# A change to a kernel

A Trainium2 kernel in raw Bass. Each change is traced through the code before it is run; then its result is given, and at the end why.

## The inputs

The reference program's inputs, by name, type and shape:

~~~text
x: float32 [16, 512, 256]
ctx_768: float32 [16, 1601, 192]
L0_xattn_Wq: float32 [256, 256]
L0_xattn_Wk: float32 [192, 256]
L0_xattn_Wv: float32 [192, 256]
L0_xattn_Wo: float32 [256, 256]
L0_xattn_bo: float32 [256]
L0_ffn_w_gate: float32 [704, 256]
L0_ffn_w_up: float32 [704, 256]
L0_ffn_w_down: float32 [256, 704]
~~~

## The kernel

This version passes the check below. Parts that the changes do not touch are left out, as marked.

~~~python
from contextlib import ExitStack
# ... lines 2 to 8 stand in the diff
AX_X = mybir.AxisListType.X
P = 128
HEADS, HEAD_DIM = 16, 16
PER_GROUP = 4
PHASES = HEADS // PER_GROUP
D = HEADS * HEAD_DIM
NQ = 512
QT = NQ // P
# ... lines 17 to 25 stand in the diff
EXPONENT_BITS = 0x7F800000
PIECES = 4
POST_AT = [
    [3, 8, 10, 11, 15, 16, 18, 21, 24, 25, 26, 29, 29, 34],
    [24, 28, 30, 34, 36, 36, 38, 38, 41, 42, 45, 50, 52, 53],
# ... lines 31 to 48 left out
    half = 2 * key_tiles
    at = {}
# ... lines 51 to 97 left out
        for h, event in zip(PRE_AT, pre, strict=True):
# ... lines 99 to 106 left out
        self.heads_T = heads_T
        self.stats, self.mean_var, self.rstd = stats, mean_var, rstd
        self.xq, self.xq_grid, self.xq_small, self.xq_T = xq, xq_grid, xq_small, xq_T
        self.h, self.h_grid, self.h_small, self.h_T = h, h_grid, h_small, h_T
def build(nc, x, ctx_768, Wq, Wk, Wv, Wo, bo, w_gate, w_up, w_down, out):
    B = x.shape[0]
    NK, C = ctx_768.shape[1:]
    F = w_gate.shape[0]
    KEY_TILES = -(-NK // P)
    TAIL = NK - (KEY_TILES - 1) * P
    C1 = C - P
    FT = -(-F // P)
    FTAIL = F - (FT - 1) * P
    STEPS = PHASES * KEY_TILES
    KW = NK + NK % 2
    V1 = HEAD_DIM + 1
    assert B % 2 == 0 and B >= 4 and D == 2 * P and KEY_TILES == 13 and FT == 6
    def key_rows(m):
        return P if m < KEY_TILES - 1 else TAIL
    def chunk(c):
# ... lines 127 to 133 stand in the diff
    gate_w = [min(GW, F - j * GW) for j in range(-(-F // GW))]
    EVENTS = {kind: events(kind, KEY_TILES, len(gate_w)) for kind in ("first", "middle", "last", "tail")}
    PROLOGUE = [("load_ctx", 0), ("load_k",), ("load_x",), ("load_ctx", 1), ("load_q",), ("load_v",), ("load_o",),
                ("ctx_T", 0, 0), ("ctx_T", 0, 1), ("load_ctx", 2), ("ln1_stats",),
                ("ctx_T", 1, 0), ("ctx_T", 1, 1), ("load_ctx", 3), ("ln1_apply",),
                ("k_proj", 0, 0), ("ctx_T", 2, 0), ("ctx_T", 2, 1), ("k_proj", 0, 1), ("x_T", 0), ("x_T", 1),
                ("k_proj", 0, 2), ("ctx_T", 3, 0), ("ctx_T", 3, 1), ("q_proj", 0), ("k_proj", 0, 3)]
    assert CHUNKS == 4
    PROLOGUE += ([("stack", 0, j) for j in range(PER_GROUP)] + [("stack", 1, 0)] + [("bias",), ("q_proj", 1)]
                 + [("k_proj", 1, c) for c in range(CHUNKS)] + [("v_proj", n) for n in range(7)])
    EARLY = len(PROLOGUE) - 10
    def split_number(kind, event):
        name, half = event[:2]
        e = [("q_proj", half)] + [("k_proj", half, c) for c in range(CHUNKS)]
        if kind == "start":
            e = [e for e in PROLOGUE if e[0] in ("q_proj", "k_proj") and e[1] == half]
        return (CHUNKS + 1) * half + e.index(event)
# ... lines 151 to 156 left out
    R_START, R_FIRST, R_BODY = (len(ROUND[k]) for k in ("start", "first", "middle"))
    PIECE_RING, SCORE_RING = 3, 2
# ... lines 159 to 164 left out
        return event[0] in ("x_T", "ctx_T", "xq_T", "h_T", "w_T", "heads_out", "heads_T", "maxima", "bias")
# ... lines 166 to 178 left out
    def sequence(kind):
# ... lines 180 to 217 left out
        for g in range(PHASES):
# ... lines 219 to 234 left out
            for m, fill in enumerate(steps):
                upto = round(NPIECE * sum(window[:m + 1]) / sum(window)) if sum(window) else 0
                items = [(SCORE_PLACE[j], ("scores", g * KEY_TILES + m, j)) for j in range(PER_GROUP)]
                items += [((i + PIECE_SHIFT) / (upto - n), ("piece", (g + 1) % PHASES, n + i)) for i in range(upto - n)]
                total, done = sum(c for c, _ in fill) or 1, 0
                for c, item in fill:
                    items.append(((done + c / 2) / total, item))
                    done += c
                seq += [item for _, item in sorted(items, key=lambda t: t[0])]
# ... lines 244 to 251 stand in the diff
    def later(batch, n):
        return batch[0], batch[1] + n
    def at_start(batch):
        return batch[0] is None and batch[1] == 0
    def index(batch):
        return count(batch, 1, 0)
# ... lines 258 to 266 left out
        batch, k = round_number(kind, batch, event)
# ... lines 268 to 275 left out
    ctx = ExitStack()
    with ctx:
        def sb(name, shape, dt):
            return ctx.enter_context(nc.sbuf_tensor(name, shape, dt))
        def ps(name, shape, dt):
# ... lines 281 to 297 stand in the diff
        wq_sb = sb("wq_sb", [P, 2, D], F32)
        wo_sb = sb("wo_sb", [P, 2, D], F32)
        wk_sb = sb("wk_sb", [P, 2, D], F32)
        wv_sb = sb("wv_sb", [P, 2, D], F32)
        x_in = sb("x_in", [P, QT, D], F32)
# ... lines 303 to 316 stand in the diff
        stats2 = sb("stats2", [P, 6], F32)
# ... lines 318 to 324 stand in the diff
        h = sb("h", [P, 2, F], F32)
# ... lines 326 to 335 stand in the diff
        zero = sb("zero", [P, 1], F32)
        piece_ps = ps("piece_ps", [P, PIECE_RING, 512], F32)
        score_ps = ps("score_ps", [P, SCORE_RING, 512], F32)
        out_ps = ps("out_ps", [P, 512], F32)
        work_ps = ps("work", [P, 2, 512], F32)
        work_filled = sem("work_filled")
        work_drained = [sem(f"work_drained{i}") for i in range(2)]
        scores_ready = sem("scores_ready")
        probs_ready = sem("probs_ready")
        pv_done = sem("pv_done")
        group_taken = sem("group_taken")
# ... lines 347 to 353 stand in the diff
        resid_ready = sem("resid_ready")
        ln2_step = sem("ln2_step")
        ln2_rstd = sem("ln2_rstd")
        xq_step = sem("xq_step")
        xq_round = sem("xq_round")
        tanh_ready = sem("tanh_ready")
        silu_step = sem("silu_step")
        inv_ready = sem("inv_ready")
        h_step = sem("h_step")
        h_round = sem("h_round")
# ... lines 364 to 369 stand in the diff
        o_loaded = sem("o_loaded")
        ident_ready = sem("ident_ready")
        x_loaded = sem("x_loaded")
        resid_loaded = sem("resid_loaded")
        ctx_loaded = [sem(f"ctx_loaded{i}") for i in range(2)]
        w_loaded = [sem(f"w_loaded{i}") for i in range(2)]
# ... lines 376 to 382 stand in the diff
            n = 1
            for size in shape:
                n *= size
            ap = ap[:, first:first + n]
            return ap if len(shape) == 1 else ap.rearrange("p (a b) -> p a b", a=shape[0])
        def quarter(kind, t):
# ... lines 389 to 405 stand in the diff
            return work_drained[work_bank(kind, batch, event)], bank_rounds(kind, batch, event) + 1
        def run(eng, body):
            body("first", (None, 0))
            with eng.Fori(0, (B - 2) // 2) as i:
                body("middle", (i, 1))
                body("middle", (i, 2))
            body("last", (None, B - 1))
            body("tail", (None, B))
# ... lines 414 to 422 left out
        out_rows = out.rearrange("b (p t) d -> b p t d", t=QT)
        def resid_batch(kind, batch):
            return later(batch, -1)
# ... lines 426 to 430 left out
        def _(sp):
            def load_192(to, w):
                sp.dma_start(to[:, 0, :], w[0:P, :]).then_inc(kv_loaded, 16)
                sp.dma_start(to[P - C1:P, 1, :], w[P:C, :]).then_inc(kv_loaded, 16)
# ... lines 435 to 445 left out
            def handle(kind, batch, event):
# ... lines 447 to 454 left out
                elif name == "load_o":
                    sp.dma_start(wo_sb[:], Wo.rearrange("(k p) n -> p k n", p=P)).then_inc(o_loaded, 16)
                    sp.dma_start(bias_row, bo.rearrange("(a d) -> a d", a=1)).then_inc(o_loaded, 16)
                elif name == "load_x":
                    body_before_done(kind, batch, ("x_T", 1))
                    sp.dma_start(x_in[:], x_rows[index(nxt)]).then_inc(x_loaded, 16)
                elif name == "load_ctx":
                    c = event[1]
                    a, w = chunk(c)
                    if c >= 2:
                        sp.wait_ge(work_filled, rounds_until(kind, batch, ("ctx_T", c - 2, 1)))
# ... lines 466 to 472 left out
                    else:
                        sp.dma_start(ctx_in[0:w, c % 2, 0, :], ctx_768[index(nxt), a:a + w, :]
                                     ).then_inc(ctx_loaded[c % 2], 16)
                elif name == "load_resid":
                    if kind != "first":
                        sp.wait_ge(*drained(kind, batch, ("out_proj", QT - 1)))
                    sp.dma_start(resid[:], x_rows[index(batch)]).then_inc(resid_loaded, 16)
                elif name == "stack":
                    g, j = event[1:]
                    par = g % 2
# ... lines 483 to 511 stand in the diff
                if kind == "first":
                    sp.wait_ge(work_filled, rounds_until("start", None, start_event))
                elif kind != "start":
                    sp.wait_ge(scores_ready, count(batch, NSCORES * PHASES, 0))
# ... lines 516 to 518 left out
            load_w(1)
            def body(kind, batch):
                for _, es in sorted(EVENTS[kind].items()):
                    for e in es:
# ... lines 523 to 529 stand in the diff
                name = event[0]
                if name == "q_proj":
                    return [("x_T", 0), ("x_T", 1)]
                if name == "k_proj":
                    return [("ctx_T", event[2], 0), ("ctx_T", event[2], 1)]
                if name == "out_proj":
                    return [("heads_T", event[1])]
                if name == "heads_T":
                    return [("heads_out", PHASES - 1)]
# ... lines 539 to 543 left out
            def open_round(kind, batch, event):
                rounds = [round_number(kind, batch, e) for e in operands(event)]
                last = {(n * R_BODY + k) % 2: ((reg, n), k + 1) for (reg, n), k in rounds}
                (reg, n), k = round_number(kind, batch, event)
                last[(n * R_BODY + k) % 2] = (reg, n), k - 1
                for bank, ((reg, n), k) in sorted(last.items()):
# ... lines 550 to 552 left out
            def fill(kind, batch, event, part):
                nxt = (None, 0) if kind == "start" else later(batch, 1)
                old = later(batch, -1)
                name = event[0]
                work = work_ps[:, work_bank(kind, batch, event), :]
                if part == 0:
# ... lines 559 to 566 stand in the diff
                    for t in range(QT):
                        last = pe.transpose(work[:, t * P:(t + 1) * P], x_in[:, t, k * P:(k + 1) * P], ident[:])
                elif name == "ctx_T":
                    c, of = event[1:]
                    if kind == "start" and (c, of) == (0, 0):
                        pe.wait_ge(ident_ready, 2)
                    pe.wait_ge(ctx_loaded[c % 2], count(nxt, 32, 16 * (c // 2 + 1)))
                    a, w = chunk(c)
                    lo = 0 if of == 0 else C - P
                    for t in range(-(-w // P)):
                        r = min(P, w - t * P)
                        last = pe.transpose(work[:, t * P:t * P + r], ctx_in[0:r, c % 2, t, lo:lo + P], ident[0:r, 0:r])
                elif name == "q_proj":
# ... lines 580 to 582 left out
                    last = pe.matmul(work[:], wq_sb[:, part, e * P:(e + 1) * P], x_T[:, part, :],
                                     start=(part == 0), stop=(part == 1))
                elif name == "k_proj":
# ... lines 586 to 589 left out
                    if part == 0:
                        last = pe.matmul(work[:, 0:w], wk_sb[:, 0, e * P:(e + 1) * P], ctx_T[:, 0, a:a + w], start=True, stop=False)
                    else:
                        last = pe.matmul(work[:, 0:w], wk_sb[P - C1:P, 1, e * P:(e + 1) * P], ctx_T[P - C1:P, 1, a:a + w], start=False, stop=True)
                elif name == "v_proj":
                    m, u = 2 * event[1] + part, part
                    if kind == "start" and m == 0:
                        pe.wait_ge(kv_loaded, 4 * 16)
                    r, a = key_rows(m), m * P
                    pe.matmul(work[0:r, u * D:(u + 1) * D], ctx_T[:, 0, a:a + r], wv_sb[:, 0, :], start=True, stop=False)
# ... lines 600 to 607 stand in the diff
                    for t in range(QT):
                        last = pe.transpose(work[:, t * P:(t + 1) * P], group_out[:, t * P:(t + 1) * P], ident[:])
                elif name == "heads_T":
                    for k in range(2):
                        last = pe.transpose(work[:, k * P:(k + 1) * P], heads[:, old[1] % 2, event[1], k * P:(k + 1) * P], ident[:])
                elif name == "out_proj":
                    for k in range(2):
                        last = pe.matmul(work[:, 0:D], quarter(kind, event[1]).heads_T[:, k, :], wo_sb[:, k, :], start=(k == 0), stop=(k == 1))
                elif name == "xq_T":
                    pe.wait_ge(xq_round, count(old, 3 * QT, 3 * (event[1] + 1)))
                    for k in range(2):
                        last = pe.transpose(work[:, k * P:(k + 1) * P], quarter(kind, event[1]).xq[:, k * P:(k + 1) * P], ident[:])
                elif name == "gate_up":
# ... lines 621 to 623 left out
                    for k in range(2):
                        last = pe.matmul(work[:, u * GW:u * GW + w], quarter(kind, t).xq_T[:, k, :], wgu_T[:, k, u, j * GW:j * GW + w],
                                         start=(k == 0), stop=(k == 1))
                elif name == "h_T":
                    t, of = event[1:]
                    pe.wait_ge(h_round, count(old, 3 * QT, 3 * (t + 1)))
# ... lines 630 to 632 left out
                elif name == "down":
                    for c in range(2 * part, 2 * part + 2):
                        n = P if c < FT - 1 else FTAIL
                        last = pe.matmul(work[:, 0:D], quarter(kind, event[1]).h_T[0:n, c, :], wd_T[0:n, c, :], start=(c == 0), stop=(c == FT - 1))
                elif name == "w_T":
                    i, of = event[1:]
                    pe.wait_ge(w_round, 3 * (i + 1))
                    if i < 6:
                        rows = P if i < FT - 1 else FTAIL
                        for u in range(4):
                            last = pe.transpose(work[:, u * P:u * P + rows], h[0:rows, i % 2, u * P:(u + 1) * P], ident[0:rows, 0:rows])
                    else:
                        for c in range(4 * of, min(4 * of + 4, FT)):
                            n = P if c < FT - 1 else FTAIL
                            last = pe.transpose(work[0:n, (c % 4) * P:(c % 4 + 1) * P], h[:, i % 2, c * P:c * P + n], ident[:])
                if part == len(round_parts(event)) - 1:
                    last.then_inc(work_filled, 1)
            def scores(batch, g, m, j):
# ... lines 651 to 662 stand in the diff
                if m == 0:
                    if g or not at_start(batch):
                        pe.wait_ge(group_taken, count(batch, PHASES, g))
                for j in range(PER_GROUP):
                    last = pe.matmul(out_ps[32 * j:32 * j + V1, :], v_ones[0:r, batch[1] % 2, m, PER_GROUP * g + j, :],
                                     probs[0:r, step % 2, j, :], start=(m == 0), stop=(m == KEY_TILES - 1))
                last.then_inc(pv_done, 1)
            def piece(batch, g, n):
                par = g % 2
                j, t, c = n // (QT * PIECES), n // PIECES % QT, n % PIECES
                if t == 0 and c == 0:
                    pe.wait_ge(k_stacked[par][j], count(batch, 2 * KSTACKED, KSTACKED * (g // 2 + 1)))
# ... lines 675 to 683 stand in the diff
                        fill(kind, batch, *item)
                    elif what == "scores":
                        scores(*at_step(batch, item[0]), item[1])
                    elif what == "weighted":
# ... lines 688 to 693 left out
        def _(act):
            def handle(kind, batch, event):
                nxt = (None, 0) if kind == "start" else later(batch, 1)
                old = later(batch, -1)
# ... lines 698 to 701 left out
                this_drained = work_drained[work_bank(kind, batch, event)]
                act.wait_ge(work_filled, rounds_until(kind, batch, event))
                if name == "bias":
                    act.copy(bias[:], work[:, 0:D]).then_inc(this_drained, 1)
                elif name == "x_T":
                    act.copy(x_T[:, event[1], :], work[:]).then_inc(this_drained, 1)
                elif name == "ctx_T":
                    c, part = event[1:]
                    a, w = chunk(c)
# ... lines 711 to 732 stand in the diff
                    act.copy(quarter(kind, event[1]).xq_T, work[:, 0:D].rearrange("p (k t) -> p k t", k=2)).then_inc(this_drained, 1)
                elif name == "gate_up":
                    t, j = event[1:]
                    w, n = gate_w[j], len(gate_w)
                    if n * t + j >= 2:
                        act.wait_ge(silu_step, count(old, n * QT, n * t + j))
                    act.activation(tanh_g[:, (n * t + j) % 2, 0:w], work[:, 0:w], ACT.Tanh, scale=0.5).then_inc(tanh_ready, 1)
                elif name in ("h_T", "w_T"):
                    i, part = event[1:]
                    if name == "w_T" and i < 6:
                        rows = P if i < FT - 1 else FTAIL
                        act.copy(wgu_T[:, :, :, i * P:i * P + rows].rearrange("p k u r -> p u k r"),
                                 work[:].rearrange("p (u k r) -> p u k r", u=2, k=2)[:, :, :, 0:rows]).then_inc(this_drained, 1)
                        return
                    to = quarter(kind, i).h_T if name == "h_T" else wd_T[:, :, (i - 6) * P:(i - 5) * P]
                    if part == 0:
                        act.copy(to[:, 0:4, :], work[:].rearrange("p (c t) -> p c t", c=4)).then_inc(this_drained, 1)
                    else:
                        act.copy(to[:, 4, :], work[:, 0:P])
                        act.copy(to[0:FTAIL, 5, :], work[0:FTAIL, P:2 * P]).then_inc(this_drained, 1)
            def exp(batch, g, m, j):
                r, step = key_rows(m), g * KEY_TILES + m
                act.wait_ge(scores_ready, count(batch, NSCORES * PHASES, PER_GROUP * step + j + 1))
                if j == 0 and (not at_start(batch) or step >= 2):
                    act.wait_ge(pv_done, count(batch, STEPS, step - 1))
# ... lines 758 to 779 left out
        def _(dve):
# ... lines 781 to 793 left out
            def fp4_grid(src, grid, done, base):
                dve.wait_ge(done, base(5))
                dve.tensor_scalar(grid.bitcast(I32), src.bitcast(I32), EXPONENT_BITS, None, ALU.bitwise_and).then_inc(done, 1)
                dve.wait_ge(done, base(6))
                dve.tensor_scalar(grid, grid, 1.0, ROUNDER, ALU.max, ALU.mult).then_inc(done, 1)
            def handle(kind, batch, event):
# ... lines 800 to 802 left out
                if name in ROUNDS:
                    work = work_ps[:, work_bank(kind, batch, event), :]
                    this_drained = work_drained[work_bank(kind, batch, event)]
# ... lines 806 to 808 left out
                if name == "ln1_stats":
                    dve.wait_ge(x_loaded, count(nxt, 16, 16))
                    for t in range(QT):
                        last = dve.bn_stats(stats[:, t, :], x_in[:, t, :])
                    last.then_inc(ln1_step, 1)
                    dve.wait_ge(ln1_step, count(nxt, 3, 1))
                    dve.memset(pause[:], 0.0)
                    for t in range(QT):
                        last = dve.bn_aggr(mean_var[:, t, :], stats[:, t, :])
                    last.then_inc(ln1_step, 1)
                elif name == "ln1_apply":
                    dve.wait_ge(ln1_rstd, count(nxt, 2, 2))
                    for t in range(QT):
# ... lines 822 to 852 stand in the diff
                    filled()
                    v = work[:].rearrange("p (t j c) -> p t j c", t=QT, j=PER_GROUP)
                    dve.reciprocal(inv_sum[:], v[:, :, :, HEAD_DIM]).then_inc(inv_ready, 1)
                    dve.wait_ge(inv_ready, count(of, PHASES, g + 1))
                    w = PER_GROUP * HEAD_DIM
                    to = heads[:, of[1] % 2, :, g * w:(g + 1) * w].rearrange("p t (j c) -> p t j c", j=PER_GROUP)
                    dve.tensor_tensor(to, v[:, :, :, 0:HEAD_DIM],
                                      inv_sum[:].rearrange("p t (j o) -> p t j o", o=1).broadcast_to([P, QT, PER_GROUP, HEAD_DIM]),
                                      ALU.mult).then_inc(this_drained, 1)
                elif name == "out_proj":
# ... lines 863 to 868 stand in the diff
                    dve.wait_ge(ln2_step, count(old, 3 * QT, 3 * t + 1))
                    dve.memset(pause[:], 0.0)
                    dve.bn_aggr(q.mean_var, q.stats).then_inc(ln2_step, 1)
                elif name == "ln2_apply":
                    t = event[1]
                    dve.wait_ge(ln2_rstd, count(old, 2 * QT, 2 * (t + 1)))
                    dve.tensor_scalar(q.xq, x1[:, t, :], q.mean_var[:, 0:1], q.rstd, ALU.subtract, ALU.mult).then_inc(ln2_step, 1)
                    dve.wait_ge(ln2_step, count(old, 3 * QT, 3 * t + 3))
                    fp4_max(q.xq, q.xq_small, xq_step, lambda k: count(old, 7 * QT, 7 * t + k))
                elif name == "xq_scale":
                    base = (lambda k: count(old, 7 * QT, 7 * event[1] + k))
                    fp4_scale(q.xq, q.xq_small, xq_step, base)
                    fp4_grid(q.xq, q.xq_grid, xq_step, base)
                elif name == "gate_up":
                    t, j = event[1:]
                    w, n = gate_w[j], len(gate_w)
                    dve.wait_ge(tanh_ready, count(old, n * QT, n * t + j + 1))
                    half = (n * t + j) % 2
                    dve.scalar_tensor_tensor(out=tanh_g[:, half, 0:w], in0=tanh_g[:, half, 0:w], scalar=1.0, in1=work[:, 0:w],
                                             op0=ALU.add, op1=ALU.mult).then_inc(silu_step, 1)
                    dve.wait_ge(silu_step, count(old, n * QT, n * t + j + 1))
                    dve.scalar_tensor_tensor(out=q.h[:, j * GW:j * GW + w], in0=tanh_g[:, half, 0:w], scalar=0.5,
                                             in1=work[:, GW:GW + w], op0=ALU.mult, op1=ALU.mult).then_inc(this_drained, 1)
# ... lines 892 to 902 left out
                elif name in ("w_max", "w_scale", "w_grid"):
                    i = event[1]
                    base = (lambda k: 7 * i + k)
                    src = w_view(i)
                    small = h_small[0:src.shape[0], :, 0:src.shape[1] // BLOCK]
                    if name == "w_max":
# ... lines 909 to 912 left out
                        fp4_max(src, small, w_step, base)
                    elif name == "w_scale":
                        fp4_scale(src, small, w_step, base)
                    else:
                        fp4_grid(src, h_grid[0:src.shape[0], 0:src.shape[1]], w_step, base)
# ... lines 918 to 937 stand in the diff
                    if what == "piece":
                        reduce_piece(next_groups_batch(kind, batch, item[0]), *item)
# ... lines 940 to 947 stand in the diff
                    elif what == "round" and item[1] == len(round_parts(item[0])) - 1:
                        drain = item[0]
                if drain:
                    handle(kind, batch, drain)
# ... lines 952 to 954 left out
        def _(pool):
            pool.memset(ident[:], 0.0).then_inc(ident_ready, 1)
            pool.wait_ge(ident_ready, 1)
            pool.affine_select(out=ident[:], in_=ident[:], compare_op=ALU.not_equal, fill=1.0, base=0,
                               pattern=[[-1, P]], channel_multiplier=1).then_inc(ident_ready, 1)
# ... lines 960 to 971 stand in the diff
                pool.wait_ge(done, base(1))
                pool.tensor_tensor(src, src, grid, ALU.subtract).then_inc(done, 1)
                pool.wait_ge(done, base(2))
                n = src.shape[1] // BLOCK
                pool.tensor_tensor(fp4_blocks(src), fp4_blocks(src), over_block(scale, n), ALU.mult).then_inc(done, 1)
            def handle(kind, batch, event):
                nxt = (None, 0) if kind == "start" else later(batch, 1)
                old = later(batch, -1)
                name = event[0]
                if name in ("out_proj", "xq_scale", "h_grid"):
                    q = quarter(kind, event[1])
                if name == "ln1_stats":
                    pool.wait_ge(ln1_step, count(nxt, 3, 2))
                    pool.tensor_tensor(rstd[:], mean_var[:, :, 1], eps[:], ALU.add).then_inc(ln1_rstd, 1)
                    pool.wait_ge(ln1_rstd, count(nxt, 2, 1))
                    pool.tensor_tensor(rstd[:], rstd[:], minus_half[:], ALU.pow).then_inc(ln1_rstd, 1)
                elif name in ("q_proj", "k_proj"):
                    half = event[1]
                    if name == "q_proj":
                        n, a, w, parts = split_number(kind, event), 0, NQ, q_parts
# ... lines 992 to 1001 stand in the diff
                                       ALU.add).then_inc(resid_ready, 1)
                elif name == "out_proj":
                    t = event[1]
                    pool.wait_ge(ln2_step, count(old, 3 * QT, 3 * t + 2))
                    pool.tensor_tensor(q.rstd, q.mean_var[:, 1:2], eps[:, 0:1], ALU.add).then_inc(ln2_rstd, 1)
                    pool.wait_ge(ln2_rstd, count(old, 2 * QT, 2 * t + 1))
                    pool.tensor_tensor(q.rstd, q.rstd, minus_half[:, 0:1], ALU.pow).then_inc(ln2_rstd, 1)
                elif name == "xq_scale":
                    t = event[1]
                    fp4_round(q.xq, q.xq_grid, q.xq_small[:, 1, :], xq_step, count(old, 7 * QT, 7 * (t + 1)),
# ... lines 1012 to 1046 left out
~~~

## The check

Each version is built for the chip and then run in the instruction-level simulator with its race detector on. The run must end, and the outputs must be finite and agree with the reference within bounds. A version can fail by a data race, a semaphore race, a deadlock, NaN or inf, wrong values, a read of memory that it has not written, or a refusal by the build. The simulator fills memory that was never written with NaN and refuses most reads of bytes that still belong to an earlier tile.

## Change 1, to the kernel above

~~~diff
--- before.py
+++ after.py
@@ -2,7 +2,7 @@
 import concourse.bass as bass
 from concourse import mybir
 F32 = mybir.dt.float32
-BF16 = mybir.dt.bfloat16
+F32R = mybir.dt.float32r
 I32 = mybir.dt.int32
 ALU = mybir.AluOpType
 ACT = mybir.ActivationFunctionType
@@ -17,9 +17,11 @@
 BLOCK = 16
 LN_EPS = 1e-5
 SCORE_SCALE = HEAD_DIM ** -0.5
-STACK = [(0, 0), (0, 1), (0, 2), (1, 0), (1, 1), (2, 0)]
+STACK = [(0, 0), (0, 1), (1, 0)]
 SROWS = len(STACK) * HEAD_DIM
-SHIFT = 3
+SHIFT = 2
+HALF = P // 2
+PAIRS = PER_GROUP + 1
 TINY = 1e-12
 BELOW_TIE = 1.0 - 2.0 ** -22
 ROUNDER = 1.5 * 2.0 ** 22
@@ -127,7 +129,8 @@
         a = c * NQ
         return a, min(NQ, NK - a)
     CHUNKS = -(-NK // NQ)
-    piece_at = [NK * c // PIECES for c in range(PIECES + 1)]
+    PIECE_W = NK // PIECES // 2 * 2
+    piece_at = [(PIECE_W * c, PIECE_W * (c + 1)) for c in range(PIECES - 1)] + [(NK - (NK - PIECE_W * (PIECES - 1) + 1) // 2 * 2, NK)]
     NSCORES = PER_GROUP * KEY_TILES
     NPIECE = PER_GROUP * QT * PIECES
     GW = 256
@@ -244,8 +247,10 @@
                 n = upto
         return seq
     SEQUENCE = {k: sequence(k) for k in ("start", "first", "middle", "last", "tail")}
-    def slot(g, j):
-        return PER_GROUP if j == 0 and g >= 2 else j
+    def place(g, j):
+        half = j % 2 if g % 2 == 0 else 1 - j % 2
+        pair = PAIRS - 1 if j == 0 and g >= 2 else g % 2 * 2 + j // 2
+        return half, pair
     def count(batch, per, k):
         reg, n = batch
         return n * per + k if reg is None else reg * (2 * per) + (n * per + k)
@@ -281,17 +286,16 @@
             return ctx.enter_context(nc.psum_tensor(name, shape, dt))
         def sem(name):
             return ctx.enter_context(nc.semaphore(name))
-        k_stack = sb("k_stack", [SROWS + SHIFT, 2, PER_GROUP + 1, KW], BF16)
-        q_stack = sb("q_stack", [SROWS + SHIFT, 2, PER_GROUP + 1, NQ], BF16)
-        k_parts = sb("k_parts", [P, 2, 3, KW], BF16)
-        q_parts = sb("q_parts", [P, 2, 3, NQ], BF16)
+        k_stack = sb("k_stack", [P, PAIRS, KW], F32R)
+        q_stack = sb("q_stack", [P, PAIRS, NQ], F32R)
+        k_parts = sb("k_parts", [P, 2, 2, KW], F32)
+        q_parts = sb("q_parts", [P, 2, 2, NQ], F32)
         v_ones = sb("v_ones", [P, 2, KEY_TILES, HEADS, V1], F32)
         probs = sb("probs", [P, 2, PER_GROUP, NQ], F32)
         piece_max = sb("piece_max", [P, PER_GROUP * QT, PIECES], F32)
         neg_max = sb("neg_max", [P, PER_GROUP * QT], F32)
-        neg_rest = sb("neg_rest", [P, PER_GROUP * QT], F32)
-        neg_parts = sb("neg_parts", [P, P // (PER_GROUP * QT), PER_GROUP * QT], BF16)
-        neg_rows = sb("neg_rows", [SHIFT * PER_GROUP * QT, P], BF16)
+        neg_parts = sb("neg_parts", [P, P // (SHIFT * QT), SHIFT, QT], F32)
+        neg_rows = sb("neg_rows", [SHIFT * PER_GROUP * QT, P], F32)
         group_out = sb("group_out", [P, NQ], F32)
         inv_sum = sb("inv_sum", [P, QT, PER_GROUP], F32)
         heads = sb("heads", [P, 2, QT, D], F32)
@@ -303,14 +307,12 @@
         x_T = sb("x_T", [P, 2, NQ], F32)
         ctx_in = sb("ctx_in", [P, 2, 4, C], F32)
         ctx_T = sb("ctx_T", [P, 2, KW], F32)
-        rest = sb("rest", [P, 2, NQ], F32)
         stats = sb("stats", [P, QT, 6], F32)
         mean_var = sb("mean_var", [P, QT, 2], F32)
         rstd = sb("rstd", [P, QT], F32)
         wgu_T = sb("wgu_T", [P, 2, 2, F], F32)
         wd_T = sb("wd_T", [P, FT, D], F32)
         bias = sb("bias", [P, D], F32)
-        ones_row = sb("ones_row", [1, P], F32)
         resid = sb("resid", [P, QT, D], F32)
         heads_T = sb("heads_T", [P, 2, P], F32)
         x1 = sb("x1", [P, QT, D], F32)
@@ -318,7 +320,6 @@
         mean_var2 = sb("mean_var2", [P, 2], F32)
         rstd2 = sb("rstd2", [P, 1], F32)
         xq = sb("xq", [P, D], F32)
-        xq_grid = sb("xq_grid", [P, D], F32)
         xq_small = sb("xq_small", [P, 3, D // BLOCK], F32)
         xq_T = sb("xq_T", [P, 2, P], F32)
         tanh_g = sb("tanh_g", [P, 2, GW], F32)
@@ -326,10 +327,9 @@
         h_grid = sb("h_grid", [P, F], F32)
         h_small = sb("h_small", [P, 3, F // BLOCK], F32)
         h_T = sb("h_T", [P, FT, P], F32)
-        y = sb("y", [P, 2, D], F32)
         bias_row = resid[0:1, 0, :]
+        ones_row = heads_T[0:1, 0, :]
         ident = sb("ident", [P, P], F32)
-        ident16 = sb("ident16", [P, P], BF16)
         minus_half = sb("minus_half", [P, QT], F32)
         eps = sb("eps", [P, QT], F32)
         pause = sb("pause", [P, 1], F32)
@@ -347,7 +347,6 @@
         pieces_ready = sem("pieces_ready")
         pieces_max = sem("pieces_max")
         shift_step = sem("shift_step")
-        part0_ready = sem("part0_ready")
         split_step = sem("split_step")
         ln1_step = sem("ln1_step")
         ln1_rstd = sem("ln1_rstd")
@@ -364,6 +363,7 @@
         w_step = sem("w_step")
         w_round = sem("w_round")
         const_ready = sem("const_ready")
+        ones_ready = sem("ones_ready")
         cleared = sem("cleared")
         kv_loaded = sem("kv_loaded")
         q_loaded = sem("q_loaded")
@@ -376,7 +376,7 @@
         k_stacked = [[sem(f"k_stacked{i}_{j}") for j in range(PER_GROUP)] for i in range(2)]
         q_stacked = [[sem(f"q_stacked{i}_{j}") for j in range(PER_GROUP)] for i in range(2)]
         shift_loaded = [sem(f"shift_loaded{i}") for i in range(2)]
-        y_free = [sem(f"y_free{i}") for i in range(2)]
+        x1_free = [sem(f"x1_free{i}") for i in range(2)]
         KSTACKED = 16 * len(STACK)
         block = ctx.enter_context(nc.Block())
         def flat(ap, first, *shape):
@@ -389,17 +389,17 @@
             if kind != "tail":
                 return Quarter(
                     heads_T=heads_T[:], stats=stats2[:], mean_var=mean_var2[:], rstd=rstd2[:],
-                    xq=xq[:], xq_grid=xq_grid[:], xq_small=xq_small[:], xq_T=xq_T[:],
+                    xq=xq[:], xq_grid=h_grid[:, 0:D], xq_small=xq_small[:], xq_T=xq_T[:],
                     h=h[:, t % 2, :], h_grid=h_grid[:], h_small=h_small[:], h_T=h_T[:])
             old_probs = probs[:].rearrange("p s j q -> p (s j q)")
             old_v = v_ones[:, B % 2].rearrange("p m h v -> p (m h v)")
-            old_rest = rest[:].rearrange("p s q -> p (s q)")
+            old_parts = k_parts[:, 0, 0, :]
             small, big = 3 * D // BLOCK, 3 * F // BLOCK
             return Quarter(
                 heads_T=ctx_T[:, :, (QT + t) * P:(QT + t + 1) * P], xq_T=ctx_T[:, :, t * P:(t + 1) * P],
                 stats=stats[:, t, :], mean_var=mean_var[:, t, :], rstd=rstd[:, t:t + 1],
                 xq=x_in[:, t, :], xq_grid=x_T[:, t // 2, t % 2 * D:(t % 2 + 1) * D],
-                xq_small=flat(old_rest, t * small, 3, D // BLOCK), h_small=flat(old_rest, QT * small + t * big, 3, F // BLOCK),
+                xq_small=flat(old_parts, t * small, 3, D // BLOCK), h_small=flat(old_parts, QT * small + t * big, 3, F // BLOCK),
                 h=flat(old_v, t * F, F), h_grid=flat(old_probs, t * F, F),
                 h_T=h_T[:] if t % 2 else flat(old_probs, QT * F, FT, P))
         def drained(kind, batch, event):
@@ -483,29 +483,32 @@
                     now = -1 if kind == "start" else (g - (2 if j == 0 else 1)) % PHASES
                     of = batch if g > now >= 0 else nxt
                     half, first = g // 2, g % 2 * PER_GROUP
+                    row_half, pair = place(g, j)
+                    if kind == "start" and g == j == 0:
+                        sp.wait_ge(ones_ready, 2)
                     if j == 0 and g % 2 == 0:
                         parts_split(of, half)
                     if j == 1 and kind != "start" and (kind != "first" or g != 1):
                         sp.wait_ge(scores_ready, count(batch, NSCORES * PHASES, NSCORES * now))
                     rows = slice((first + j) * HEAD_DIM, (first + j + 1) * HEAD_DIM)
                     for n, (qp, kp) in enumerate(STACK):
-                        to = slice(n * HEAD_DIM, (n + 1) * HEAD_DIM)
-                        sp.dma_start(q_stack[to, par, slot(g, j), :], q_parts[rows, half, qp, :]).then_inc(q_stacked[par][j], 16)
-                        sp.dma_start(k_stack[to, par, slot(g, j), 0:NK], k_parts[rows, half, kp, 0:NK]).then_inc(k_stacked[par][j], 16)
+                        to = slice(row_half * HALF + n * HEAD_DIM, row_half * HALF + (n + 1) * HEAD_DIM)
+                        sp.dma_start(q_stack[to, pair, :].bitcast(F32), q_parts[rows, half, qp, :]).then_inc(q_stacked[par][j], 16)
+                        sp.dma_start(k_stack[to, pair, 0:NK].bitcast(F32), k_parts[rows, half, kp, 0:NK]).then_inc(k_stacked[par][j], 16)
                 elif name == "maxima":
                     g = event[1]
                     sp.wait_ge(*drained(kind, batch, event))
-                    for n in range(SHIFT):
-                        r = PER_GROUP * QT
-                        first = slot(g, 0) // PER_GROUP
-                        sp.dma_start(q_stack[SROWS + n:SROWS + n + 1, g % 2, first:first + PER_GROUP, :].rearrange("o j (t c) -> o (j t) c", c=P),
-                                     neg_rows[n * r:(n + 1) * r, :]).then_inc(shift_loaded[g % 2], 16)
+                    for j in range(PER_GROUP):
+                        row_half, pair = place(g, j)
+                        to = slice(row_half * HALF + SROWS, row_half * HALF + SROWS + SHIFT)
+                        sp.dma_start(q_stack[to, pair, :].bitcast(F32).rearrange("n (t c) -> n t c", c=P),
+                                     neg_rows[j * SHIFT * QT:(j + 1) * SHIFT * QT, :]).then_inc(shift_loaded[g % 2], 16)
                 elif name == "w_T" and event[1] + 2 < 8 and (event[1] < 6 or event[2] == 1):
                     load_w(event[1] + 2)
                 elif name == "down":
                     t = event[1]
                     sp.wait_ge(*drained(kind, batch, event))
-                    sp.dma_start(out_rows[index(resid_batch(kind, batch)), :, t, :], y[:, t % 2, :]).then_inc(y_free[t % 2], 16)
+                    sp.dma_start(out_rows[index(resid_batch(kind, batch)), :, t, :], x1[:, t, :]).then_inc(x1_free[t % 2], 16)
             def parts_split(of, half):
                 sp.wait_ge(split_step, count(of, 4 * (CHUNKS + 1), 2 * (CHUNKS + 1) * (half + 1)))
             def body_before_done(kind, batch, start_event):
@@ -523,7 +526,7 @@
                         handle(kind, batch, e)
             run(sp, body)
             for n in range(2):
-                sp.wait_ge(y_free[n], 16 * (B * QT // 2 + 1))
+                sp.wait_ge(x1_free[n], 16 * (B * QT // 2 + 2))
         @block.tensor
         def _(pe):
             def operands(event):
@@ -559,8 +562,8 @@
                     open_round(kind, batch, event)
                 if name == "bias":
                     pe.wait_ge(o_loaded, 2 * 16)
-                    pe.wait_ge(const_ready, 7)
-                    last = pe.matmul(work[:, 0:D], ones_row[:], bias_row, start=True, stop=True)
+                    pe.wait_ge(const_ready, 5)
+                    last = pe.matmul(work[:, 0:D], ones_row, bias_row, start=True, stop=True)
                 elif name == "x_T":
                     k = event[1]
                     pe.wait_ge(ln1_step, count(nxt, 3, 3))
@@ -600,8 +603,8 @@
                     last = pe.matmul(work[0:r, u * D:(u + 1) * D], ctx_T[P - C1:P, 1, a:a + r], wv_sb[P - C1:P, 1, :], start=False, stop=True)
                 elif name == "maxima":
                     g = event[1]
-                    pe.wait_ge(shift_step, count(nxt if g == 0 else batch, 5 * PHASES, 5 * (g + 1)))
-                    last = pe.transpose(work[:, 0:P // 2].bitcast(BF16), neg_parts[:].rearrange("p s r -> p (s r)"), ident16[:])
+                    pe.wait_ge(shift_step, count(nxt if g == 0 else batch, 3 * PHASES, 3 * (g + 1)))
+                    last = pe.transpose(work[:, 0:P], neg_parts[:].rearrange("p j n t -> p (j n t)"), ident[:])
                 elif name == "heads_out":
                     g = event[1]
                     pe.wait_ge(group_taken, count(old if g == PHASES - 1 else batch, PHASES, g + 1))
@@ -651,12 +654,14 @@
                 par, r, n = g % 2, key_rows(m), PER_GROUP * m + j
                 if n == 0:
                     if g == 0 and at_start(batch):
-                        pe.wait_ge(cleared, 2 + PER_GROUP + 1)
-                    pe.wait_ge(shift_loaded[par], count(batch, 96, 48 * (g // 2 + 1)))
+                        pe.wait_ge(cleared, 2)
+                    pe.wait_ge(shift_loaded[par], count(batch, 128, 64 * (g // 2 + 1)))
                 if not at_start(batch) or g or n >= SCORE_RING:
                     pe.wait_ge(probs_ready, count(batch, NSCORES * PHASES, NSCORES * g + banks_free(n, SCORE_RING, NSCORES)))
-                pe.matmul(score_ps[0:r, n % SCORE_RING, :], k_stack[:, par, slot(g, j), m * P:m * P + r],
-                          q_stack[:, par, slot(g, j), :], start=True, stop=True).then_inc(scores_ready, 1)
+                half, pair = place(g, j)
+                rows = slice(half * HALF, half * HALF + SROWS + SHIFT)
+                pe.matmul(score_ps[0:r, n % SCORE_RING, :], k_stack[rows, pair, m * P:m * P + r],
+                          q_stack[rows, pair, :], start=True, stop=True).then_inc(scores_ready, 1)
             def weighted(batch, g, m):
                 r, step = key_rows(m), g * KEY_TILES + m
                 pe.wait_ge(probs_ready, count(batch, NSCORES * PHASES, PER_GROUP * (step + 1)))
@@ -675,9 +680,11 @@
                     pe.wait_ge(q_stacked[par][j], count(batch, 2 * KSTACKED, KSTACKED * (g // 2 + 1)))
                 if not at_start(batch) or g or n >= PIECE_RING:
                     pe.wait_ge(pieces_max, count(batch, PHASES * NPIECE, g * NPIECE + banks_free(n, PIECE_RING, NPIECE)))
-                lo, hi = piece_at[c], piece_at[c + 1]
-                pe.matmul(piece_ps[:, n % PIECE_RING, 0:hi - lo], q_stack[0:SROWS, par, slot(g, j), t * P:(t + 1) * P],
-                          k_stack[0:SROWS, par, slot(g, j), lo:hi], start=True, stop=True).then_inc(pieces_ready, 1)
+                lo, hi = piece_at[c]
+                half, pair = place(g, j)
+                rows = slice(half * HALF, half * HALF + SROWS)
+                pe.matmul(piece_ps[:, n % PIECE_RING, 0:hi - lo], q_stack[rows, pair, t * P:(t + 1) * P],
+                          k_stack[rows, pair, lo:hi], start=True, stop=True).then_inc(pieces_ready, 1)
             def body(kind, batch):
                 for what, *item in SEQUENCE[kind]:
                     if what == "round":
@@ -711,22 +718,22 @@
                     lo = 0 if part == 0 else P - C1
                     act.copy(ctx_T[lo:P, part, a:a + w], work[lo:P, 0:w]).then_inc(this_drained, 1)
                 elif name == "q_proj":
-                    act.copy(q_parts[:, event[1], 0, :], work[:]).then_inc(part0_ready, 1)
+                    act.copy(q_parts[:, event[1], 1, :], work[:]).then_inc(this_drained, 1)
                 elif name == "k_proj":
                     e, c = event[1:]
                     a, w = chunk(c)
-                    act.copy(k_parts[:, e, 0, a:a + w], work[:, 0:w]).then_inc(part0_ready, 1)
+                    act.copy(k_parts[:, e, 1, a:a + w], work[:, 0:w]).then_inc(this_drained, 1)
                 elif name == "v_proj":
                     m = 2 * event[1]
                     n = min(2, KEY_TILES - m)
                     r = key_rows(m)
                     if kind == "start" and m == 0:
-                        act.wait_ge(const_ready, 7)
+                        act.wait_ge(const_ready, 5)
                     act.copy(v_ones[0:r, nxt[1] % 2, m:m + n, :, 0:HEAD_DIM],
                              work[0:r, 0:n * D].rearrange("p (m h d) -> p m h d", m=n, h=HEADS)).then_inc(this_drained, 1)
                 elif name == "maxima":
                     n = SHIFT * PER_GROUP * QT
-                    act.copy(neg_rows[:], work[0:n, 0:P // 2].bitcast(BF16)).then_inc(this_drained, 1)
+                    act.copy(neg_rows[:], work[0:n, 0:P]).then_inc(this_drained, 1)
                 elif name == "heads_T":
                     act.copy(quarter(kind, event[1]).heads_T, work[:, 0:D].rearrange("p (k t) -> p k t", k=2)).then_inc(this_drained, 1)
                 elif name == "xq_T":
@@ -822,31 +829,17 @@
                         last = dve.tensor_scalar(x_in[:, t, :], x_in[:, t, :], mean_var[:, t, 0:1], rstd[:, t:t + 1],
                                                  ALU.subtract, ALU.mult)
                     last.then_inc(ln1_step, 1)
-                elif name in ("q_proj", "k_proj"):
-                    half = event[1]
-                    if name == "q_proj":
-                        n, a, w, parts = split_number(kind, event), 0, NQ, q_parts
-                    else:
-                        n, (a, w), parts = split_number(kind, event), chunk(event[2]), k_parts
-                    dve.wait_ge(part0_ready, count(nxt, 2 * (CHUNKS + 1), n + 1))
-                    if not (kind == "start" and n < 2):
-                        dve.wait_ge(split_step, count(nxt, 4 * (CHUNKS + 1), 2 * n - 2))
-                    dve.tensor_tensor(rest[:, n % 2, 0:w], work[:, 0:w], parts[:, half, 0, a:a + w],
-                                      ALU.subtract).then_inc(this_drained, 1)
                 elif name == "max_parts":
                     g = event[1]
                     of = nxt if g == 0 else batch
-                    step = (lambda k: count(of, 5 * PHASES, 5 * g + k))
+                    step = (lambda k: count(of, 3 * PHASES, 3 * g + k))
                     dve.wait_ge(pieces_max, count(of, PHASES * NPIECE, NPIECE * (g + 1)))
                     dve.tensor_reduce(neg_max[:], piece_max[:], AX_X, ALU.max, negate=True).then_inc(shift_step, 1)
                     dve.wait_ge(shift_step, step(1))
-                    dve.tensor_copy(neg_parts[:, 0, :], neg_max[:]).then_inc(shift_step, 1)
+                    by_head = neg_max[:].rearrange("p (j t) -> p j t", j=PER_GROUP)
+                    dve.tensor_copy(neg_parts[:, 0:PER_GROUP, 0, :].bitcast(F32R), by_head).then_inc(shift_step, 1)
                     dve.wait_ge(shift_step, step(2))
-                    dve.tensor_tensor(neg_rest[:], neg_max[:], neg_parts[:, 0, :], ALU.subtract).then_inc(shift_step, 1)
-                    dve.wait_ge(shift_step, step(3))
-                    dve.tensor_copy(neg_parts[:, 1, :], neg_rest[:]).then_inc(shift_step, 1)
-                    dve.wait_ge(shift_step, step(4))
-                    dve.tensor_tensor(neg_parts[:, 2, :], neg_rest[:], neg_parts[:, 1, :], ALU.subtract).then_inc(shift_step, 1)
+                    dve.tensor_tensor(neg_parts[:, 0:PER_GROUP, 1, :].bitcast(F32R), by_head, neg_parts[:, 0:PER_GROUP, 0, :], ALU.subtract).then_inc(shift_step, 1)
                 elif name == "heads_out":
                     g = event[1]
                     of = old if g == PHASES - 1 else batch
@@ -863,6 +856,7 @@
                     t = event[1]
                     filled()
                     dve.wait_ge(resid_ready, count(old, 1, 1))
+                    dve.wait_ge(x1_free[t % 2], count(old, 32, 16 * (t // 2 + 1)))
                     dve.tensor_tensor(x1[:, t, :], work[:, 0:D], resid[:, t, :], ALU.add).then_inc(this_drained, 1)
                     dve.wait_ge(*drained(kind, batch, event))
                     dve.bn_stats(q.stats, x1[:, t, :]).then_inc(ln2_step, 1)
@@ -918,20 +912,17 @@
                 elif name == "down":
                     t = event[1]
                     filled()
-                    dve.wait_ge(y_free[t % 2], count(old, 32, 16 * (t // 2 + 1)))
-                    dve.tensor_tensor(y[:, t % 2, :], work[:, 0:D], x1[:, t, :], ALU.add).then_inc(this_drained, 1)
+                    dve.tensor_tensor(x1[:, t, :], work[:, 0:D], x1[:, t, :], ALU.add).then_inc(this_drained, 1)
             def reduce_piece(batch, g, n):
                 j, t, c = n // (QT * PIECES), n // PIECES % QT, n % PIECES
-                row = (slot(g, j) - slot(g, 0) // PER_GROUP) * QT + t
+                row = j * QT + t
                 dve.wait_ge(pieces_ready, count(batch, PHASES * NPIECE, g * NPIECE + n + 1))
-                dve.tensor_reduce(piece_max[:, row, c:c + 1], piece_ps[:, n % PIECE_RING, 0:piece_at[c + 1] - piece_at[c]],
+                dve.tensor_reduce(piece_max[:, row, c:c + 1], piece_ps[:, n % PIECE_RING, 0:piece_at[c][1] - piece_at[c][0]],
                                   AX_X, ALU.max).then_inc(pieces_max, 1)
             dve.memset(out_ps[:], 0.0).then_inc(cleared, 1)
             dve.memset(neg_parts[:], 0.0).then_inc(cleared, 1)
             for n in range(2):
-                dve.memset(y[:, n, :], 0.0).then_inc(y_free[n], 16)
-            def write_ones(n):
-                dve.memset(k_stack[SROWS:SROWS + SHIFT, :, n, :], 1.0).then_inc(cleared, 1)
+                dve.memset(x1[:, n, :], 0.0).then_inc(x1_free[n], 32)
             def body(kind, batch):
                 drain = None
                 for what, *item in SEQUENCE[kind]:
@@ -940,8 +931,6 @@
                     if drain and (what == "piece" or  what == "event" and item[0][0] not in ROUNDS
                                   or what == "round" and item[1] == 0):
                         handle(kind, batch, drain)
-                        if kind == "start" and drain[:2] in (("k_proj", 0), ("q_proj", 0)):
-                            write_ones(split_number(kind, drain))
                         drain = None
                     if what == "event" and item[0][0] not in ROUNDS:
                         handle(kind, batch, item[0])
@@ -960,12 +949,14 @@
             pool.memset(minus_half[:], -0.5).then_inc(const_ready, 1)
             pool.memset(eps[:], LN_EPS).then_inc(const_ready, 1)
             pool.memset(zero[:], 0.0).then_inc(const_ready, 1)
-            pool.memset(ones_row[:], 1.0).then_inc(const_ready, 1)
-            pool.memset(ident16[:], 0.0).then_inc(const_ready, 1)
+            pool.memset(ones_row, 1.0).then_inc(const_ready, 1)
             pool.memset(v_ones[:, :, :, :, HEAD_DIM:V1], 1.0).then_inc(const_ready, 1)
-            pool.wait_ge(const_ready, 6)
-            pool.affine_select(out=ident16[:], in_=ident16[:], compare_op=ALU.not_equal, fill=1.0, base=0,
-                               pattern=[[-1, P]], channel_multiplier=1).then_inc(const_ready, 1)
+            pool.wait_ge(const_ready, 5)
+            for row_half in range(2):
+                if row_half:
+                    pool.wait_ge(ones_ready, 1)
+                to = slice(row_half * HALF + HALF // 2, (row_half + 1) * HALF)
+                pool.memset(k_stack[to, :, :].bitcast(F32), 1.0).then_inc(ones_ready, 1)
             def fp4_round(src, grid, scale, ready, total, done, base):
                 pool.wait_ge(ready, total)
                 pool.tensor_tensor(src, src, grid, ALU.add).then_inc(done, 1)
@@ -992,10 +983,11 @@
                     else:
                         n, (a, w), parts = split_number(kind, event), chunk(event[2]), k_parts
                     pool.wait_ge(*drained(kind, batch, event))
-                    pool.tensor_tensor(parts[:, half, 1, a:a + w], rest[:, n % 2, 0:w], zero[:].broadcast_to([P, w]), ALU.add).then_inc(split_step, 1)
+                    pool.tensor_tensor(parts[:, half, 0, a:a + w].bitcast(F32R), parts[:, half, 1, a:a + w],
+                                       zero[:].broadcast_to([P, w]), ALU.add).then_inc(split_step, 1)
                     pool.wait_ge(split_step, count(nxt, 4 * (CHUNKS + 1), 2 * n + 1))
-                    pool.tensor_tensor(parts[:, half, 2, a:a + w], rest[:, n % 2, 0:w], parts[:, half, 1, a:a + w],
-                                       ALU.subtract).then_inc(split_step, 1)
+                    pool.tensor_tensor(parts[:, half, 1, a:a + w].bitcast(F32R), parts[:, half, 1, a:a + w],
+                                       parts[:, half, 0, a:a + w], ALU.subtract).then_inc(split_step, 1)
                 elif name == "add_bias":
                     pool.wait_ge(resid_loaded, count(batch, 16, 16))
                     pool.tensor_tensor(resid[:], resid[:], bias[:].rearrange("p (o d) -> p o d", o=1).broadcast_to([P, QT, D]),
~~~

### Trace

1. The hunks, in order.
- Constants: F32R replaces BF16. STACK has 3 entries, SROWS = 48, SHIFT = 2, HALF = 64, PAIRS = 5.
- `piece_at` becomes (lo, hi) pairs of even width.
- `place(g, j)` replaces `slot` and returns a row half and a pair.
- `k_stack` [128, 5, KW] and `q_stack` [128, 5, 512] are F32R. The parts are F32 with 2 planes. `neg_parts` is [128, 16, 2, 4] and `neg_rows` is [32, 128].
- `rest`, `y`, `xq_grid`, `ident16` and `neg_rest` go. `ones_row` aliases `heads_T[0:1, 0, :]` and `xq_grid` aliases `h_grid[:, 0:D]`. The tail smalls move to `k_parts[:, 0, 0, :]`.
- `part0_ready` goes, `ones_ready` is new, `y_free` becomes `x1_free`.
- SP: stack and maxima DMAs go to row halves, the store reads `x1`, and the final wait is `16 * (B * QT // 2 + 2)`.
- PE: `const_ready` 5, `shift_step` 3 per group, `shift_loaded` 64 per group, and F32R matmuls at partition 0 or 64.
- ACT drains `q_proj` and `k_proj` into plane 1.
- DVE: the split goes, `out_proj` gains an `x1_free` wait, `down` adds in place, and the start memsets hit `x1` with +32.
- Pool: ones memsets into `k_stack`, and an in-place split.

2. Do the `x1_free` totals agree? In the passing code each semaphore starts at 16 and receives 2 stores per batch, ending at 16·(2B+1). The new code starts at 32 and ends at 32 + 32B = 16·(2B+2). That equals the final SP wait, so the ending cannot hang on this count.

3. Does the new wait protect `x1[:, t]`? The wait is `dve.wait_ge(x1_free[t % 2], count(old, 32, 16 * (t // 2 + 1)))`, placed ahead of `dve.tensor_tensor(x1[:, t, :], work[:, 0:D], resid[:, t, :], ALU.add)`. The target is 32·old + 16 for t = 0, 1 and 32·old + 32 for t = 2, 3.
- `x1_free[0]` holds 32 after the memset, 48 after the store of batch 0, t = 0, and 64 after the store of batch 0, t = 2.
- old = 0: the targets 16 and 32 are met by the memset. No store of the same quarter precedes them.
- old = 1, t = 0: the target 48 needs the store of (0, t = 0), which read `x1[:, 0]`. That is the right one.
- old = 1, t = 2: the target 64 needs (0, t = 2), also the right one.
- old = B−1, t = 2: the target 32B is 32 + 16·(2B−2), which is all stores of batches 0 to B−2.
In number the waits name the correct store.

4. Can a different increment meet these targets? The first case is 16, waited for at old = 0, t = 0 and t = 1. The memset does `then_inc(x1_free[n], 32)` in one jump from 0 to 32, so the semaphore never holds 16. Only that one increment can satisfy the wait, so on the machine it is unambiguous. Whether the detector objects to a target inside a jump, the Trainium skill does not say.

5. The second case is 48. In the passing code, the store of t = 2 read `y[:, 0]`, and its writer first waited `y_free[0]` for `count(old, 32, 16 * (t // 2 + 1))`. For old = 0 and t = 2 that is 32, meaning the initial 16 plus the store of t = 0. So each semaphore had at most one DMA in flight.
- That wait is removed from `down`.
- The SP store of t = 2 now waits only `drained(kind, batch, ("down", 2))`.
- DVE's `down` for t = 2 waits only `filled()`.
- DVE's `out_proj` wait for old = 0, t = 2 is 32, met by the memset.
No printed wait on `x1_free[0]` orders the issue of store (0, 2) after the completion of store (0, 0), and both increment `x1_free[0]`. The Trainium skill, DMA: Bandwidth & Descriptors, states that completion is not FIFO per issuing engine. It also states that with two DMAs in flight on one semaphore, a wait can pass on the later DMA's increments before the earlier one has landed. If nothing else orders them, the wait for 48 at old = 1, t = 0 can be met by a mix of both stores. The same would hold for t = 1 and t = 3 on `x1_free[1]`.

6. Could another wait separate the two stores? Store (0, 0) increments only `x1_free[0]`, and the printed waits on it are DVE's `out_proj` and SP's final one. For an ordering through `x1_free[0]`, a wait ≥ 48 would have to precede store (0, 2). The first such wait is `out_proj` at old = 1, which sits in the next body. The schedule of EVENTS is left out, but `old = later(batch, -1)` ties both stores of batch 0 to one body and the wait to the following one. So no wait on `x1_free[0]` separates the two stores, and the wait for 48, first reached at `out_proj` t = 0 with old = 1, is likely ambiguous. If it passes early, the write to `x1[:, 0]` is unordered with the read of store (0, 0), as a consequence.

7. Placement ring. The (half, pair) values are:
- g0: (0,0), (1,0), (0,1), (1,1).
- g1: (1,2), (0,2), (1,3), (0,3).
- g2: (0,4), (1,0), (0,1), (1,1).
- g3: (1,4), (0,2), (1,3), (0,3).
For j ≥ 1, groups g and g+2 share a place, as with the old slots, and the wait at `j == 1` on `scores_ready` guards them. The j = 0 places (0,0), (1,2), (0,4), (1,4) are each used by one group only, so reuse matches the old scheme.

8. Rows read by scores. These are rows 0–49 or 64–113. The ones memsets cover rows 32–63 and 96–127. The k stack overwrites 32–47 after `sp.wait_ge(ones_ready, 2)` at the first stack event, leaving rows 48–49 and 112–113 at 1.0. PE reaches them through `k_stacked`, which follows that wait. The q rows 48–49 come from `neg_rows[j*8:(j+1)*8]`, whose order (j n t) matches the transpose.

9. Counts. `shift_loaded` gets 4 DMAs × 16 = 64 per group and 128 per parity per batch, as waited. `shift_step` gets 3 increments per group. `cleared` gets 2. `const_ready` gets 5: `minus_half`, `eps`, `zero`, `ones_row`, `v_ones`. KSTACKED = 48 follows `len(STACK)`. `this_drained` moves from DVE to ACT with one increment per round, and Pool's `drained` wait now covers the ACT copy it reads.

10. Removed waits in the split. DVE's `split_step` wait guarded `rest`, which is gone. ACT now writes plane 1, where it wrote plane 0 before. Both planes are sources of the stack DMAs, and the schedule that puts PE's `k_stacked` and `q_stacked` waits ahead of that overwrite is in lines left out.

11. Aliases. `ones_row` is read by the bias matmul in the prologue, and ACT's first `heads_T` copy follows `work_filled` of a later round, which orders it. `xq_grid` inside `h_grid` is written by DVE at `xq_scale` while Pool reads `h_grid` in rounding. The `h_grid` handlers are left out, so this is an open data-race candidate. The tail smalls need 4·48 + 4·3·(F//16) elements, at most 768 with F ≤ 768, and KW exceeds 1536.

12. Legality and space. Scores of alternate j run on row tiles 0 and 64 into ring banks n % 2, so neighbours differ in bank. Piece widths are even and near 400, under 512. The stack DMAs use `.bitcast(F32)`, so no cast falls on the SP queue. The tail scores use r = TAIL as the stationary width in F32R, and its legality cannot be settled from the printed lines. The stacks keep 20 bytes per column. The parts grow from 12 to 16 bytes per column, roughly 8.5 KiB, against 7 KiB and more freed by `rest`, `y`, `xq_grid`, `ones_row` and `ident16`. The total is not formed here.

13. Weighing. A build refusal over F32R or space is possible but not shown. The `h_grid` alias is possible and rests on unseen lines. The shared `x1_free` semaphore with two likely unordered stores is structural on every schedule, met at the wait for 48, or earlier at the target 16 inside the jump. The forecast is a semaphore race.

Verdict before the run: it fails with a semaphore race (chance of passing: 30 in 100).

### Result

The version failed with a data race.

~~~text
RaceCondition: Serialization hazard (Pool instruction with Q7 core 0 writing SBUF partitions 96-111 then Pool instruction with Q7 core 6 writing SBUF partitions 96-111): the earlier instruction is Pool instruction #14 and engine Pool is only synchronized with Pool instructions through #13 when the current instruction issues; two Q7 cores both reading, or both writing, the same 16 SBUF partitions at the same time can corrupt data and hang the Pool engine (seen on trn2 hardware). Make the Pool engine wait for the earlier instruction's completion before it issues the current one.
Earlier instruction:
I-17655 :  PL Memset wait:S[ones_ready]>=1 out=[dt.float32@k_stack_set+768960:[[8010, 32], [1, 8010]]] mode=Const constant=1065353216  update:S[ones_ready]++1
Current instruction:
I-17657 :  PL TensorTensor wait:S[ln1_step]>=2 out=[dt.float32@rstd_set:[[4, 128], [1, 4]]] in=[dt.float32@mean_var_set+1:[[8, 128], [2, 4]], dt.float32@eps_set:[[4, 128], [1, 4]]] op=AluOpType.add  update:S[ln1_rstd]++1
~~~

## Trying a fix

The message sets Pool instruction #14, the `k_stack` memset with `row_half` 1, against the first `rstd` TensorTensor. Cores are counted from the operand's start partition: the memset starts at 96, so core 0 writes 96-111; `rstd` starts at 0, so core 6 writes them. The loop waits for `ones_ready` 1 before its second memset, but nothing on Pool waits for 2; only SP does. The wait for `ln1_step` orders DVE work, not this memset. Pool needs `ones_ready` at 2 before leaving the loop, which covers every later handler. No other printed Pool operand starts off partition 0. Separately, steps 5 and 6 may hold: stores of quarters 0 and 2 share `x1_free[0]`, 1 and 3 share `x1_free[1]`, perhaps unordered. One semaphore per quarter removes that.

~~~diff
--- before.py
+++ after.py
@@ -377,5 +377,5 @@
         q_stacked = [[sem(f"q_stacked{i}_{j}") for j in range(PER_GROUP)] for i in range(2)]
         shift_loaded = [sem(f"shift_loaded{i}") for i in range(2)]
-        x1_free = [sem(f"x1_free{i}") for i in range(2)]
+        x1_free = [sem(f"x1_free{i}") for i in range(QT)]
         KSTACKED = 16 * len(STACK)
         block = ctx.enter_context(nc.Block())
@@ -509,5 +509,5 @@
                     t = event[1]
                     sp.wait_ge(*drained(kind, batch, event))
-                    sp.dma_start(out_rows[index(resid_batch(kind, batch)), :, t, :], x1[:, t, :]).then_inc(x1_free[t % 2], 16)
+                    sp.dma_start(out_rows[index(resid_batch(kind, batch)), :, t, :], x1[:, t, :]).then_inc(x1_free[t], 16)
             def parts_split(of, half):
                 sp.wait_ge(split_step, count(of, 4 * (CHUNKS + 1), 2 * (CHUNKS + 1) * (half + 1)))
@@ -526,6 +526,6 @@
                         handle(kind, batch, e)
             run(sp, body)
-            for n in range(2):
-                sp.wait_ge(x1_free[n], 16 * (B * QT // 2 + 2))
+            for n in range(QT):
+                sp.wait_ge(x1_free[n], 16 * (B + 1))
         @block.tensor
         def _(pe):
@@ -857,5 +857,5 @@
                     filled()
                     dve.wait_ge(resid_ready, count(old, 1, 1))
-                    dve.wait_ge(x1_free[t % 2], count(old, 32, 16 * (t // 2 + 1)))
+                    dve.wait_ge(x1_free[t], count(old, 16, 16))
                     dve.tensor_tensor(x1[:, t, :], work[:, 0:D], resid[:, t, :], ALU.add).then_inc(this_drained, 1)
                     dve.wait_ge(*drained(kind, batch, event))
@@ -922,6 +922,6 @@
             dve.memset(out_ps[:], 0.0).then_inc(cleared, 1)
             dve.memset(neg_parts[:], 0.0).then_inc(cleared, 1)
-            for n in range(2):
-                dve.memset(x1[:, n, :], 0.0).then_inc(x1_free[n], 32)
+            for n in range(QT):
+                dve.memset(x1[:, n, :], 0.0).then_inc(x1_free[n], 16)
             def body(kind, batch):
                 drain = None
@@ -958,4 +958,5 @@
                 to = slice(row_half * HALF + HALF // 2, (row_half + 1) * HALF)
                 pool.memset(k_stack[to, :, :].bitcast(F32), 1.0).then_inc(ones_ready, 1)
+            pool.wait_ge(ones_ready, 2)
             def fp4_round(src, grid, scale, ready, total, done, base):
                 pool.wait_ge(ready, total)
~~~

Both `ones_ready` increments come from Pool with no outside dependency, so the new wait cannot deadlock and orders the memset at 96 before `rstd`. Each `x1_free[t]` starts at 16 and gains 16 per batch, ending at 16 * (B + 1); the next store follows the wait for the previous one. Two more semaphores are needed. The `xq_grid` alias inside `h_grid`, the new tail views and the accuracy of the split stay open, and may hide a second fault. Chance of passing: 72 in 100.

The patched version passed the check.

The run confirms that Pool's wait for 2 cures the reported hazard, though the patched version was not run on a chip. It gives up nothing of the change. A wait in `ln1_stats` before the add would also serve. "No other printed Pool operand starts off partition 0" is false: the `row_half` 0 memset starts at 32, and Pool already waits for it. Calling the stores "unordered" rests on left-out SP lines; the `x1_free` hunks, costing two semaphores, were not tested alone.

## Why change 1 failed

The rule comes from the message: two Q7 cores must not both write the same 16 partitions at once, here in different tensors. The Trainium skill, GPSIMD Engine Reference, agrees that consecutive Pool instructions are no barrier between cores. The message reports harm on trn2. The add also stands in the passing kernel, where the printed Pool instructions before it all start at partition 0, likely keeping each partition on one core.

The trace in hindsight. Step 8 visited the memsets but followed only their consumers: "The k stack overwrites 32–47 after `sp.wait_ge(ones_ready, 2)`". It never looked at the next Pool instruction. The printed `if row_half:` with `pool.wait_ge(ones_ready, 1)` showed these memsets being serialized on Pool itself, with no such wait after the second.

Step 13 called the `x1_free` ambiguity "structural on every schedule". The counts of steps 2, 3 and 5 recount correctly, but the first run stopped at the Pool pair, and the patched version had separate semaphores. The certainty went beyond the printed lines, since the schedule is left out. The patched version keeps the `h_grid` alias of step 11 and drew no report. Step 13's "or earlier at the target 16 inside the jump" does not hold. The memset's single increment is the only one that this wait counts, and the stores' increments come after it, so that wait is not ambiguous.

To carry over. When the operands of two Pool instructions start at different partitions, work out which Q7 core serves each 16 partitions. If different cores would both write, or both read, the same 16, the later instruction needs the earlier one's completion before it issues, even when the tensors differ. A wait on another engine does not by itself give Pool that order.
